# A change to a kernel

A Trainium2 kernel in raw Bass for eight cores. Each change is traced through the code before it is run; then its result is given, and at the end why.

## The inputs

The reference program's inputs, by name, type and shape, before any split over the cores:

~~~text
x: float32 [32, 64, 128]
ctx_1024: float32 [32, 64, 128]
mask_BxS2_bk0: bool [32, 64]
L0_attn_in_proj_w: float32 [128, 512]
L0_attn_conv_w: float32 [256, 1, 3]
L0_attn_conv_b: float32 [256]
L0_attn_x_proj_w: float32 [256, 288]
L0_attn_dt_proj_w: float32 [256, 256]
L0_attn_dt_proj_b: float32 [256]
L0_attn_out_proj_w: float32 [256, 128]
L0_attn_A_log: float32 [256, 16]
L0_attn_D_param: float32 [256]
L0_xattn_Wq: float32 [128, 1024]
L0_xattn_Wkv: float32 [128, 2048]
L0_xattn_Wo: float32 [1024, 128]
L0_xattn_bo: float32 [128]
L0_ffn_gate_w: float32 [128, 8]
L0_ffn_gate_up_w: float32 [8, 128, 512]
L0_ffn_down_w: float32 [8, 256, 128]
L1_attn_Wqkv: float32 [128, 384]
L1_attn_bqkv: float32 [384]
L1_attn_Wproj: float32 [128, 128]
L1_attn_bproj: float32 [128]
L1_xattn_Wq: float32 [128, 128]
L1_xattn_bq: float32 [128]
L1_xattn_Wk: float32 [128, 128]
L1_xattn_bk: float32 [128]
L1_xattn_Wv: float32 [128, 128]
L1_xattn_bv: float32 [128]
L1_xattn_Wo: float32 [128, 128]
L1_xattn_bo: float32 [128]
L1_ffn_Wr: float32 [128, 8]
L1_ffn_br: float32 [8]
L1_ffn_W1: float32 [8, 128, 512]
L1_ffn_b1: float32 [8, 512]
L1_ffn_W2: float32 [8, 512, 128]
L1_ffn_b2: float32 [8, 128]
~~~

## The kernel

This version passes the check below. Parts that the changes do not touch are left out, as marked.

~~~python
from contextlib import ExitStack
import numpy as np
import concourse.bass as bass
from concourse import mybir
F32 = mybir.dt.float32
BF16 = mybir.dt.bfloat16
U8 = mybir.dt.uint8
U32 = mybir.dt.uint32
ALU = mybir.AluOpType
ACT = mybir.ActivationFunctionType
AX = mybir.AxisListType
P = 128
NCORES = 8
BATCH, S, D = 32, 64, 128
GB = BATCH // NCORES
T = GB * S
NP = T // P
HEADS = 16
HP = HEADS // 2
DI = 2 * D
NC = DI // P
N = 16
E = 8
F0, F1 = 256, 512
C0, C1 = F0 // P, F1 // P
HD = D // HEADS
QUAD = 32
HQ = QUAD // HD
NQ = P // QUAD
LN_EPS = 1e-5
NEG = -float(np.finfo(np.float32).max)
FAR = 1e28
PAIR = 2
STEPS = N // PAIR
RING = 3
BANKS = 4
ONES = 6
K_IDENT = 0
K_CAUSAL = K_IDENT + P
K_CAUSAL9 = K_CAUSAL + S
K_COS = K_CAUSAL9 + S
K_SIN = K_COS + S
K_HEAD = K_SIN + S
K_SEL = K_HEAD + HQ
K_IOTA = K_SEL + 2 * N
K_HALF = K_IOTA + E
K_ALL = K_HALF + NP
def shape_constants():
    k = np.zeros((P, K_ALL), np.float32)
    k[:, K_IDENT:K_CAUSAL] = np.eye(P)
    i = (np.arange(P) % S)[:, None]
    j = np.arange(S)[None, :]
    k[:, K_CAUSAL:K_CAUSAL9] = np.where(j > i, np.float32(NEG), np.float32(0))
    k[:, K_CAUSAL9:K_COS] = np.where(j > i, np.float32(-1e9), np.float32(0))
    inv = (np.float32(1) / np.float32(10000) ** (np.arange(0, HD, 2, dtype=np.float32) / np.float32(HD)))
    freq = (np.arange(S, dtype=np.float32)[:, None] * inv[None, :]).astype(np.float32)
    d = np.arange(P) % HD
    k[:, K_COS:K_SIN] = np.cos(freq)[:, d // 2].T
    k[:, K_SIN:K_HEAD] = np.sin(freq)[:, d // 2].T * np.where(d % 2 == 0, -1, 1)[:, None]
    k[:, K_HEAD:K_SEL] = np.where(np.arange(P)[:, None] % QUAD // HD == np.arange(HQ)[None, :], np.float32(HD) ** np.float32(-0.5), 0)
# ... lines 61 to 64 left out
PACKS = {
# ... lines 66 to 75 left out
STREAMS = NP
GATE_SLOT = 4
def bank_slot(m, e):
    return e + 1 if m == 1 and e >= GATE_SLOT else e
def experts(t, m):
    steps = []
    for i in range(E + 2):
        if i < E:
            steps.append(("up", t, m, i))
        if i == 0:
            steps.append(("route", t, m))
        if 1 <= i <= E:
            steps.append(("act", t, m, i - 1))
        if i == 1:
            steps.append(("gates", t, m))
        if m == 1 and i == GATE_SLOT - 1:
            steps.append(("expert_bias", t))
        if i >= 2:
            steps.append(("down", t, m, i - 2))
    return steps
def scan(t):
    steps = [("spread", t, 0)]
    for s in range(STEPS):
        steps += [("decay", t, s)]
        if s % 2 == 0:
            steps.append(("copy_c", t, s // 2))
            if s // 2 + 1 < STEPS // 2:
                steps.append(("spread", t, s // 2 + 1))
        steps += [("scan", t, s), ("weigh", t, s), ("add", t, s)]
    return steps
def attention(t, k):
    inner = [("mask1", t, k), ("max1", t, k), ("probs", t, k), ("values1", t, k), ("turn_out", t, k), ("out1", t, k)]
    return [("scores1", t, k), *inner, ("stats", t, 3 + k), ("norm", t, 3 + k)]
def program(t):
    steps = []
    if t == 1:
        steps += [("keys0", t, u) for u in range(HP // 2)] + [("values_c", t, i) for i in range(2 * NP)] + [("context", t, k) for k in range(2)]
    steps += scan(t) + [("gate_y", t), ("mix", t), ("stats", t, 1), ("norm", t, 1)]
    steps += [("queries0", t), ("scores0", t), ("add_mask", t), ("max0", t), ("shift0", t), ("sum0", t), ("probs", t, 0), ("values0", t), ("out0", t)]
    steps += [("stats", t, 2), ("norm", t, 2)] + experts(t, 0) + [("stats", t, 3), ("norm", t, 3)]
    steps += [("project1", t), ("rotate", t, 1), ("rotate", t, 0)] + attention(t, 1) + [("queries_x", t)] + attention(t, 2) + experts(t, 1)
    return steps
TURNS = {
    "tensor": (
        1, 2, 1, 2, 4, 1, 2, 3, 2, 2, 2, 1, 1, 2, 2, 5, 1, 8, 3, 1, 1, 1, 3, 1, 4, 1, 1, 2,
        1, 1, 1, 2, 2, 2, 3, 2, 1, 1, 1, 5, 2, 2, 1, 3, 4, 1, 3, 3, 1, 1, 1, 1, 2, 1, 8, 1,
        2, 1, 1, 1, 1, 1, 3, 1, 1, 4, 1, 12, 1, 1, 1, 1),
    "scalar": (
        1, 1, 2, 1, 4, 1, 5, 6, 1, 2, 1, 6, 1, 1, 1, 1, 1, 1, 1, 1, 5, 2, 1, 1, 1, 3, 2, 4,
        1, 1, 3, 1, 2, 2, 2, 2, 6, 1, 2, 1, 1, 4, 1, 2, 1, 2, 1, 4),
    "gpsimd": (
        8, 1, 1, 1, 1, 8, 1, 1, 1, 1, 1, 1, 2, 1, 1, 2, 3, 2, 1, 3, 1),
    "vector": (
        6, 1, 1, 3, 1, 2, 1, 1, 2, 1, 1, 6, 2, 4, 2, 4, 6, 2, 2, 1, 3, 2, 2, 2, 1, 1, 1, 1,
        2, 1, 1, 1, 2, 2, 1, 1, 1, 2, 1, 3, 1, 1, 1, 3, 2, 4, 6, 4, 4, 2, 9, 1, 1, 2, 2, 1,
        2, 2, 1, 7, 1, 6, 1, 1, 1, 2, 1, 1),
}
WARM = {
    ("gate_y", 0): 3,
    ("norm", 0, 2): 3,
    ("norm", 0, 5): 1,
    ("norm", 1, 1): 5,
# ... lines 138 to 157 left out
WARM_START, WARM_NORM, WARM_CONV, WARM_DT = 13, 3, 5, 0
WARM_COLUMNS = 512
WARM_BANK = {"gate_y": 0, "queries0": 2, "scores0": 0, "probs": 2, "values0": 0, "out0": 2, "up": 0, "project1": 0, "scores1": 1, "values1": 2,
             "turn_out": 3, "out1": 0, "queries_x": 0}
def run(engine, parts):
    mine = [[step for step in program(t) if step[0] in parts] for t in range(STREAMS)]
    for turn, count in enumerate(TURNS[engine]):
        t = turn % STREAMS
        for name, *args in mine[t][:count]:
            if "keep_warm" in parts:
                parts["keep_warm"](name, *args)
            parts[name](*args)
        del mine[t][:count]
    assert not any(mine), (engine, mine)
def build(nc, a, out):
    with ExitStack() as ctx:
        def sb(name, shape, dt=F32):
            return ctx.enter_context(nc.sbuf_tensor(name, shape, dt))
        def signal(name):
            return ctx.enter_context(nc.semaphore(name))
        def signals(names):
            return [signal(n) for n in names.split()]
        def by_stream(names):
            return [[signal(f"{n}{t}") for t in range(STREAMS)] for n in names.split()]
# ... lines 182 to 188 left out
        kc = w["kc"]
        ident = kc[:, K_IDENT:K_CAUSAL]
# ... lines 191 to 208 left out
        stats = sb("stats", [P, NP, 6])
        mean_var = sb("mean_var", [P, NP, 2])
        var_eps, rstd = sb("var_eps", [P, NP]), sb("rstd", [P, NP])
        xn = sb("xn", [P, NP, D])
        xT, ctxT = sb("xT", [P, T]), sb("ctxT", [P, T])
        a_exp = sb("a_exp", [P, NC, N])
        sel = sb("sel", [96, 2 * N], BF16)
        early = sb("early", [P, 4, NC, T])
        u_conv, d_raw, dt_z, dt_e = (early[:, i] for i in range(4))
        late = sb("late", [P, 2, NC, T])
        delta, du = (late[:, i] for i in range(2))
        u_act, gate_act, y_sum = (sb(n, [P, NC, T]) for n in ("u_act", "gate_act", "y_sum"))
        bc_split, bc_mid = sb("bc_split", [96, T], BF16), sb("bc_mid", [96, T], BF16)
        bc_res = sb("bc_res", [96, T])
        decay = sb("decay", [P, RING, PAIR, NC, P])
        swept = sb("swept", [P, 2, RING, PAIR, NC, P])
        state, weighed = (swept[:, i] for i in range(2))
        c_copy = sb("c_copy", [P, 2, 2 * PAIR, P])
        mask_in, bias0 = sb("mask_in", [P, T], U8), sb("bias0", [P, T])
        QT, KT = (sb(n, [P, HP, T]) for n in ("QT", "KT"))
        OT0 = early.rearrange("p k c t -> p (k c t)").rearrange("p (h t) -> p h t", h=HP)
        V0 = sb("V0", [P, NP, HP * P])
        scores = sb("scores", [P, NP, HEADS * S])
        row_max, row_sum = sb("row_max", [P, NP, HEADS]), sb("row_sum", [P, NP, HEADS])
        probsT = sb("probsT", [P, NP, HP, P])
        q1, kT1 = ([sb(f"{n}{k}", [P, T]) for k in range(2)] for n in ("q1_", "kT1_"))
        Kx = [sb(f"Kx{k}", [P, GB, HQ, S]) for k in range(2)]
        V1 = [sb(f"V1_{k}", [P, GB, HP, 2, HD + 1]) for k in range(2)]
        rot = late.rearrange("p k c (t i) -> p t k c i", t=NP)
        O1 = sb("O1", [P, NP, D])
        O1T = sb("O1T", [P, T])
        logits = sb("logits", [P, NP, E])
        top, top_at = sb("top", [P, NP, 8]), sb("top_at", [P, NP, 8], U32)
        top_atf, top_e, top_w = sb("top_atf", [P, NP, 2]), sb("top_e", [P, NP]), sb("top_w", [P, NP, 2])
        pick = sb("pick", [P, NP, 2, E])
        gate = sb("gate", [P, NP, E])
        gateT = sb("gateT", [E, T])
        gated = sb("gated", [P, NP, RING, C0 * P])
        hidden = swept.rearrange("p k r i c t -> p (k r i c t)").rearrange("p (t r c i) -> p t r c i", t=NP, r=RING, c=C1)
        ps = ctx.enter_context(nc.psum_tensor("ps", [P, 8, 512], F32))
# ... lines 249 to 254 left out
        nz_ready, e_ready, ln_ready, delta_ready = signals("nz_ready e_ready ln_ready delta_ready")
        b_spread, c_spread, c_copied, decay_ready, bu_done, scan_done, hc_done, y_added = by_stream(
            "b_spread c_spread c_copied decay_ready bu_done scan_done hc_done y_added")
        yg_ready, mamba_done, x_mixed = by_stream("yg_ready mamba_done x_mixed")
        k0_done, k0_ready, v0_done, v0_ready, bias0_ready = signals("k0_done k0_ready v0_done v0_ready bias0_ready")
        kx_done, vx_done, kx_lin, kx_wide, vx_ready = signals("kx_done vx_done kx_lin kx_wide vx_ready")
        q0_done, q0_ready, s_done, max_ready, shifted, exp_done, sum_ready, normed = by_stream(
            "q0_done q0_ready s_done max_ready shifted exp_done sum_ready normed")
        pT_done, pT_ready, o_done, o_ready, o1T_done, o1T_ready, attn_done = by_stream("pT_done pT_ready o_done o_ready o1T_done o1T_ready attn_done")
        k1_done, q1_done, v1_done, q1_ready, k1_wide, v1_ready = by_stream("k1_done q1_done v1_done q1_ready k1_wide v1_ready")
        route_done, route_read, top_ready, tope_ready, gate_w = by_stream("route_done route_read top_ready tope_ready gate_w")
        up_done, tanh_done, h0_done, h1_act, h1_dve, down_done, acc_done = by_stream("up_done tanh_done h0_done h1_act h1_dve down_done acc_done")
        gateT_done, gateT_ready, b2_done, b2_added = by_stream("gateT_done gateT_ready b2_done b2_added")
        dve_step = signal("dve_step")
        warm = sb("warm", [P, WARM_COLUMNS], BF16)
        warm_ready = signal("warm_ready")
        block = ctx.enter_context(nc.Block())
        def bank(b, n=512):
            return ps[:, b, 0:n]
        def at(t, i, n=512):
            return ps[:, BANKS * t + i, 0:n]
        def banks(t, i):
            b = BANKS * t + i
            return ps[:, b:b + 2, :].rearrange("p k f -> p (k f)")
        def cols(t):
            return slice(t * P, (t + 1) * P)
        def norm_bank(l):
            return 3 if l == 2 else 1
        def probs_bank(k):
            return 2 if k == 0 else 0
        @block.sync
        def _(sp):
            def load(group):
                sp.dma_start(packs[group][:], a[group]).then_inc(loaded[group], 16)
            sp.dma_start(x_in[:], a["x"]).then_inc(x_loaded, 16)
            load("first")
            load("mamba")
            sp.dma_start(ctx_in[:], a["ctx"]).then_inc(ctx_loaded, 16)
            load("keys0")
            sp.dma_start(mask_in[:], a["mask"].partition_broadcast(P)).then_inc(mask_loaded, 16)
            load("attnx")
            load("attn0")
            load("moe0")
            load("attn1")
            load("moe1")
            sp.dma_start(b_2[:], a["b_2"]).then_inc(b2_loaded, 16)
            for t in range(STREAMS):
                sp.wait_ge(acc_done[t], 2 * E)
                sp.dma_start(out[:, t, :], x_res[:, t, :]).then_inc(x_stored, 16)
            sp.wait_ge(x_stored, 16 * STREAMS)
        @block.tensor
        def _(pe):
            def mm(out_ap, lhsT, rhs, start=True, stop=True):
                return pe.matmul(out_ap, lhsT, rhs, start=start, stop=stop)
            def fill(out_ap, count):
                for _ in range(count):
                    mm(out_ap, warm[:, 0:P], warm[:])
            def keep_warm(name, t, *args):
                count = WARM.get((name, t, *args), 0)
                if count:
                    fill(at(t, norm_bank(args[0]) if name == "norm" else WARM_BANK[name]), count)
            def norm(t, l):
                pe.wait_ge(xn_ready[t], l + 1)
                pe.transpose(at(t, norm_bank(l), P), xn[:, t, :], ident).then_inc(xnT_done[t], 1)
# ... lines 319 to 340 left out
            def turn_ctx():
                pe.wait_ge(ctx_loaded, 16)
                for t in range(STREAMS):
                    ins = pe.transpose(ps[:, 4, t * P:(t + 1) * P], ctx_in[:, t, :], ident)
                ins.then_inc(ctxT_done, 1)
# ... lines 346 to 394 left out
            def add_states(t, s):
                pe.wait_ge(hc_done[t], s + 1)
                for i in range(PAIR):
                    ins = mm(at(t, 3, NC * P), ident, weighed[:, s % RING, i].rearrange("p c t -> p (c t)"), s == 0 and i == 0,
                             s == STEPS - 1 and i == PAIR - 1)
                ins.then_inc(y_added[t], 1)
            def gate_y(t):
                pe.wait_ge(yg_ready[t], 1)
                for c in range(NC):
                    ins = mm(at(t, 2, D), y_sum[:, c, cols(t)], w_out[:, c, :], c == 0, c == NC - 1)
                ins.then_inc(mamba_done[t], 1)
            def queries0(t):
                pe.wait_ge(loaded["attn0"], 16)
                pe.wait_ge(xT_ready[t], 2)
                for u in range(2):
                    for h in range(HP // 2):
                        hp = u * HP // 2 + h
                        ins = mm(at(t, 2 + u)[:, h * P:(h + 1) * P], w_q0[:, hp * P:(hp + 1) * P], xT[:, cols(t)])
                    ins.then_inc(q0_done[t], 1)
            def scores0(t):
                pe.wait_ge(q0_ready[t], 2)
                pe.wait_ge(k0_ready, HP // 2)
                s_ps = banks(t, 0)
                for h in range(HP):
                    for s in range(2):
                        g = 2 * t + s
                        c = (2 * h + s) * S
                        for e in range(2):
                            r = slice(e * S, (e + 1) * S)
                            ins = mm(s_ps[r, c:c + S], QT[r, h, g * S:(g + 1) * S], KT[r, h, g * S:(g + 1) * S])
                ins.then_inc(s_done[t], 1)
            def probs(t, k):
                if k == 0:
                    pe.wait_ge(normed[t], 1)
                else:
                    pe.wait_ge(exp_done[t], k + 1)
                p_ps = banks(t, probs_bank(k))
                for h in range(HP):
                    ins = pe.transpose(p_ps[:, h * P:(h + 1) * P], scores[:, t, h * P:(h + 1) * P], ident)
                ins.then_inc(pT_done[t], 1)
            def values0(t):
                pe.wait_ge(pT_ready[t], 1)
                pe.wait_ge(v0_ready, 2 * NP)
                for h in range(HP):
                    for e in range(2):
# ... lines 440 to 443 left out
                ins.then_inc(o_done[t], 1)
            def out0(t):
                pe.wait_ge(o_ready[t], 1)
                for h in range(HP):
                    ins = mm(at(t, 2, D), OT0[:, h, cols(t)], w_o0[:, h, :], h == 0, h == HP - 1)
                ins.then_inc(attn_done[t], 1)
            def project1(t):
                pe.wait_ge(loaded["attn1"], 16)
                pe.wait_ge(xT_ready[t], 4)
                for c, b, done in ((1, 0, k1_done), (0, 2, q1_done)):
                    mm(at(t, b, P), w_qkv1[:, c * D:(c + 1) * D], xT[:, cols(t)])
                    mm(at(t, b)[:, P:2 * P], w_sw1[:, c * D:(c + 1) * D], xT[:, cols(t)]).then_inc(done[t], 1)
                project_values(BANKS * t + 3, xT, w_qkv1, (2 * t, 2 * t + 1)).then_inc(v1_done[t], 1)
            def queries_x(t):
                pe.wait_ge(xT_ready[t], 5)
                mm(at(t, 0, P), w_qkvx[:, 0:D], xT[:, cols(t)]).then_inc(q1_done[t], 1)
            def scores1(t, k):
                pe.wait_ge(q1_ready[t], k)
                if k == 1:
                    pe.wait_ge(k1_wide[t], 1)
                    pe.wait_ge(v1_ready[t], 1)
                else:
                    pe.wait_ge(kx_wide, 1)
                for s in range(2):
                    g = 2 * t + s
                    for quad in range(NQ):
                        r = slice(quad * QUAD, (quad + 1) * QUAD)
                        ins = mm(at(t, quad, HQ * S)[s * S:(s + 1) * S], q1[k - 1][r, g * S:(g + 1) * S],
                                 Kx[k - 1][r, g].rearrange("p h j -> p (h j)"))
                ins.then_inc(s_done[t], 1)
            def values1(t, k):
                pe.wait_ge(pT_ready[t], k + 1)
                pe.wait_ge(vx_ready, 1)
                f = 2 * (HD + 1)
                for h in range(HP):
                    for s in range(2):
                        ins = mm(at(t, 2)[s * S:(s + 1) * S, h * f:(h + 1) * f], probsT[:, t, h, s * S:(s + 1) * S],
                                 V1[k - 1][:, 2 * t + s, h].rearrange("p e f -> p (e f)"))
                ins.then_inc(o_done[t], 1)
            def turn_out(t, k):
                pe.wait_ge(o_ready[t], k + 1)
                pe.transpose(at(t, 3, P), O1[:, t], ident).then_inc(o1T_done[t], 1)
            def out1(t, k):
                pe.wait_ge(o1T_ready[t], k)
                mm(at(t, 0, D), O1T[:, cols(t)], w[("w_p1", "w_px")[k - 1]]).then_inc(attn_done[t], 1)
            def route(t, m):
                mm(at(t, 3, E), xT[:, cols(t)], w[("w_r0", "w_r1")[m]]).then_inc(route_done[t], 1)
            def slot_free(t, m, slot):
                if slot < RING:
# ... lines 493 to 548 left out
        def _(act):
            def norm(t, l):
                act.wait_ge(xnT_done[t], l + 1)
                act.copy(xT[:, cols(t)], at(t, norm_bank(l), P)).then_inc(xT_ready[t], 1)
            def copy_keys0(_, u):
                act.wait_ge(k0_done, u + 1)
                act.copy(KT[:, 2 * u:2 * u + 2, :].rearrange("p h t -> p (h t)"), bank(5 + u % 3)).then_inc(k0_ready, 1)
# ... lines 556 to 572 left out
            def queries0(t):
                for u in range(2):
                    act.wait_ge(q0_done[t], u + 1)
                    act.mul(QT[:, u * HP // 2:(u + 1) * HP // 2, cols(t)], at(t, 2 + u).rearrange("p (h i) -> p h i", i=P), 0.125).then_inc(q0_ready[t], 1)
            def exps(t, k):
                act.wait_ge(shifted[t], k + 1)
                act.activation(scores[:, t, :], scores[:, t, :], ACT.Exp).then_inc(exp_done[t], 1)
            def probs(t, k):
                act.wait_ge(pT_done[t], k + 1)
                act.copy(probsT[:, t].rearrange("p h q -> p (h q)"), banks(t, probs_bank(k))).then_inc(pT_ready[t], 1)
            def values0(t):
                act.wait_ge(o_done[t], 1)
                act.copy(OT0[:, :, cols(t)].rearrange("p h (s i) -> p s h i", s=2),
                         ps[:, BANKS * t:BANKS * t + 2, :].rearrange("p s (h i) -> p s h i", h=HP)).then_inc(o_ready[t], 1)
            def turn_out(t, k):
                act.wait_ge(o1T_done[t], k)
                act.copy(O1T[:, cols(t)], at(t, 3, P)).then_inc(o1T_ready[t], 1)
            def queries_x(t):
                act.wait_ge(q1_done[t], 2)
                act.activation(q1[1][:, cols(t)], at(t, 0, P), ACT.Identity, bias=w["b_qkx"][:, 0:1]).then_inc(q1_ready[t], 1)
            def gates(t, m):
                act.wait_ge(top_ready[t], m + 1)
                act.activation(top_e[:, t:t + 1], top_e[:, t:t + 1], ACT.Exp).then_inc(tope_ready[t], 1)
# ... lines 596 to 610 left out
            def expert_bias(t):
                act.wait_ge(gateT_done[t], 1)
                act.copy(gateT[:, cols(t)], at(t, GATE_SLOT % RING, P)[0:E]).then_inc(gateT_ready[t], 1)
# ... lines 614 to 636 left out
            act.wait_ge(e_ready, 1)
            act.activation(dt_e, dt_e, ACT.Ln, bias=1.0).then_inc(ln_ready, 1)
            act.activation(a_exp[:, 1], a_neg[:, 1], ACT.Exp).then_inc(a_exp_ready, 1)
            act.wait_ge(delta_ready, 1)
# ... lines 641 to 644 left out
        def _(pool):
            def stats_root(t, l):
                pool.wait_ge(var_ready[t], l + 1)
                pool.tensor_tensor(rstd[:, t:t + 1], var_eps[:, t:t + 1], kc[:, K_HALF + t:K_HALF + t + 1], ALU.pow).then_inc(rstd_ready[t], 1)
            def norm(t, l):
                if l in (1, 3, 4):
                    x, bias, name = {1: (x_mix, "bo0", "attn0"), 3: (x_res, "bo1", "attn1"), 4: (x_res, "box", "attnx")}[l]
                    pool.wait_ge(xn_ready[t], l + 1)
                    pool.wait_ge(loaded[name], 16)
                    pool.tensor_tensor(x[:, t, :], x[:, t, :], w[bias], ALU.add).then_inc(biased[t], 1)
            def weigh(t, s):
                pool.wait_ge(scan_done[t], s + 1)
                pool.wait_ge(c_copied[t], s // 2 + 1)
                if s >= RING:
                    pool.wait_ge(y_added[t], s - RING + 1)
                elif t == 1:
                    pool.wait_ge(y_added[0], STEPS)
                c_rows = c_copy[:, s // 2 % 2, s % 2 * PAIR:(s % 2 + 1) * PAIR].unsqueeze(2).to_broadcast([P, PAIR, NC, P])
                pool.tensor_tensor(weighed[:, s % RING], state[:, s % RING], c_rows, ALU.mult).then_inc(hc_done[t], 1)
            def sum0(t):
                pool.wait_ge(sum_ready[t], 1)
                v = scores[:, t, :].rearrange("p (r j) -> p r j", j=S)
                pool.tensor_tensor(v, v, row_sum[:, t, :].unsqueeze(2).to_broadcast([P, HEADS, S]), ALU.mult).then_inc(normed[t], 1)
            def max1(t, k):
                pool.wait_ge(max_ready[t], k)
                v = scores[:, t, :].rearrange("p (r j) -> p r j", j=S)
                pool.tensor_tensor(v, v, row_max[:, t, :].unsqueeze(2).to_broadcast([P, HEADS, S]), ALU.subtract).then_inc(shifted[t], 1)
            for k in range(2):
                pool.memset(V1[k][:], 0.0).then_inc(ones_set, 1)
            for i, (k, e) in enumerate((k, e) for e in range(2) for k in range(2)):
                pool.wait_ge(ones_set, 2 + i)
                pool.memset(V1[k][e * S:(e + 1) * S, :, :, e, HD:], 1.0).then_inc(ones_set, 1)
            pool.wait_ge(ones_set, ONES)
            pool.wait_ge(loaded["first"], 16)
            for t in range(STREAMS):
                stats_root(t, 0)
            run("gpsimd", {"stats": stats_root, "norm": norm, "weigh": weigh, "sum0": sum0, "max1": max1})
        @block.vector
        def _(dve):
            steps = [0]
            def link(ins):
                steps[0] += 1
                ins.then_inc(dve_step, 1)
                dve.wait_ge(dve_step, steps[0])
            def stats_of(t, l):
                src = (x_in, x_mix)[l] if l < 2 else x_res
                if l == 3:
                    dve.wait_ge(acc_done[t], E)
                link(dve.bn_stats(stats[:, t, :], src[:, t, :]))
                link(dve.bn_aggr(mean_var[:, t, :], stats[:, t, :]))
                dve.tensor_scalar(var_eps[:, t:t + 1], mean_var[:, t, 1:2], LN_EPS, None, ALU.add).then_inc(var_ready[t], 1)
            def norm(t, l):
                src = (x_in, x_mix)[l] if l < 2 else x_res
                dve.wait_ge(rstd_ready[t], l + 1)
                dve.tensor_scalar(xn[:, t, :], src[:, t, :], mean_var[:, t, 0:1], rstd[:, t:t + 1], ALU.subtract, ALU.mult).then_inc(xn_ready[t], 1)
            def scan_step(t, s):
                if s % 2 == 0:
                    dve.wait_ge(b_spread[t], s // 2 + 1)
# ... lines 703 to 705 left out
                dve.tensor_tensor(at(t, 2).rearrange("p (i c t) -> p i c t", i=PAIR, c=NC), du[:, :, cols(t)].unsqueeze(1).to_broadcast([P, PAIR, NC, P]),
                                  b_rows.unsqueeze(2).to_broadcast([P, PAIR, NC, P]), ALU.mult).then_inc(bu_done[t], 1)
                if s >= RING:
                    dve.wait_ge(hc_done[t], s - RING + 1)
                elif t == 1:
                    dve.wait_ge(hc_done[0], STEPS)
                dve.wait_ge(bu_done[t], s + 1)
                dve.wait_ge(decay_ready[t], s + 1)
                dve.tensor_tensor_scan(state[:, s % RING].rearrange("p i c t -> p (i c t)"), decay[:, s % RING].rearrange("p i c t -> p (i c t)"), at(t, 2),
                                       0.0, ALU.mult, ALU.add).then_inc(scan_done[t], 1)
            def context(t, k):
                if k == 0:
                    dve.wait_ge(loaded["attnx"], 16)
                    dve.wait_ge(kx_done, 1)
                    dve.tensor_scalar(kT1[1][:], ps[:, 4, 0:T], w["b_qkx"][:, 1:2], None, ALU.add).then_inc(kx_lin, 1)
                    dve.wait_ge(mask_loaded, 16)
                    link(dve.tensor_scalar(bias0[:], mask_in[:], -NEG, NEG, ALU.mult, ALU.add))
                    b3 = bias0[:].rearrange("p (b j) -> p b j", b=GB)
                    dve.tensor_tensor(b3, b3, kc[:, K_CAUSAL:K_CAUSAL9].unsqueeze(1).to_broadcast([P, GB, S]), ALU.min).then_inc(bias0_ready, 1)
                    dve.wait_ge(kx_lin, 1)
                    widen(1, range(GB)).then_inc(kx_wide, 1)
                else:
                    dve.wait_ge(vx_done, 1)
                    add_values(1, 5, range(GB)).then_inc(vx_ready, 1)
            def widen(k, batches):
                b = slice(batches[0], batches[-1] + 1)
                n = len(batches)
                heads = kc[:, K_HEAD:K_SEL].unsqueeze(1).unsqueeze(3).to_broadcast([P, n, HQ, S])
                keys = kT1[k][:].rearrange("p (b j) -> p b j", b=GB)[:, b].unsqueeze(2).to_broadcast([P, n, HQ, S])
                return dve.tensor_tensor(Kx[k][:, b], keys, heads, ALU.mult)
            def add_values(k, b, batches):
                dve.wait_ge(ones_set, ONES)
                g = slice(batches[0], batches[-1] + 1)
                n = len(batches)
                for e in range(2):
                    r = slice(e * S, (e + 1) * S)
                    bias = w[("bv1", "bvx")[k]][r].rearrange("p (h e d) -> p e h d", h=HP, e=2)[:, e].unsqueeze(1).to_broadcast([S, n, HP, HD])
                    ins = dve.tensor_tensor(V1[k][r, g, :, e, 0:HD], ps[r, b, 0:n * S].rearrange("p (b h d) -> p b h d", b=n, h=HP), bias, ALU.add)
                return ins
            def gate_y(t):
                dve.wait_ge(y_added[t], STEPS)
                y = y_sum[:, :, cols(t)]
                link(dve.tensor_tensor(y, y, at(t, 3, NC * P).rearrange("p (c t) -> p c t", c=NC), ALU.add))
                dve.wait_ge(gate_ready, 1)
                dve.tensor_tensor(y, y, gate_act[:, :, cols(t)], ALU.mult).then_inc(yg_ready[t], 1)
            def mix(t):
                dve.wait_ge(mamba_done[t], 1)
                dve.tensor_tensor(x_mix[:, t, :], x_in[:, t, :], at(t, 2, D), ALU.add).then_inc(x_mixed[t], 1)
                dve.wait_ge(x_mixed[t], 1)
            def rows_of(t):
                return scores[:, t, :].rearrange("p (r j) -> p r j", j=S)
            def add_mask(t):
                dve.wait_ge(s_done[t], 1)
                dve.wait_ge(bias0_ready, 1)
                bias = bias0[:, cols(t)].unsqueeze(1).to_broadcast([P, HP, P])
                link(dve.tensor_tensor(scores[:, t, :].rearrange("p (h j) -> p h j", h=HP), banks(t, 0).rearrange("p (h j) -> p h j", h=HP), bias, ALU.add))
            def max0(t):
                link(dve.reduce_max(row_max[:, t, :], rows_of(t), AX.X))
            def shift0(t):
                dve.tensor_tensor(rows_of(t), rows_of(t), row_max[:, t, :].unsqueeze(2).to_broadcast([P, HEADS, S]), ALU.subtract).then_inc(shifted[t], 1)
            def sum0(t):
                dve.wait_ge(exp_done[t], 1)
                link(dve.reduce_sum(row_sum[:, t, :], rows_of(t), AX.X))
                dve.reciprocal(row_sum[:, t, :], row_sum[:, t, :]).then_inc(sum_ready[t], 1)
            def out0(t):
                dve.wait_ge(attn_done[t], 1)
                dve.wait_ge(biased[t], 1)
                link(dve.tensor_tensor(x_res[:, t, :], x_mix[:, t, :], at(t, 2, D), ALU.add))
            def rotate(t, c):
                cos = kc[:, K_COS:K_SIN].unsqueeze(1).to_broadcast([P, 2, S])
                sin = kc[:, K_SIN:K_HEAD].unsqueeze(1).to_broadcast([P, 2, S])
# ... lines 777 to 784 left out
                    link(turned)
                    widen(0, (2 * t, 2 * t + 1)).then_inc(k1_wide[t], 1)
                else:
                    turned.then_inc(q1_ready[t], 1)
                    dve.wait_ge(v1_done[t], 1)
                    add_values(0, BANKS * t + 3, (2 * t, 2 * t + 1)).then_inc(v1_ready[t], 1)
            def mask1(t, k):
                dve.wait_ge(s_done[t], k + 1)
                column = K_CAUSAL if k == 1 else K_CAUSAL9
                bias = kc[:, column:column + S].unsqueeze(1).unsqueeze(1).to_broadcast([P, NQ, HQ, S])
                s_ps = ps[:, BANKS * t:BANKS * (t + 1), 0:HQ * S].rearrange("p q (h j) -> p q h j", j=S)
                link(dve.tensor_tensor(rows_of(t).rearrange("p (q h) j -> p q h j", q=NQ), s_ps, bias, ALU.add))
            def max1(t, k):
                dve.reduce_max(row_max[:, t, :], rows_of(t), AX.X).then_inc(max_ready[t], 1)
            def values1(t, k):
                dve.wait_ge(o_done[t], k + 1)
                o_ps = at(t, 2, HEADS * (HD + 1)).rearrange("p (h f) -> p h f", h=HEADS)
                link(dve.reciprocal(row_sum[:, t, :], o_ps[:, :, HD]))
                dve.tensor_tensor(O1[:, t].rearrange("p (h d) -> p h d", h=HEADS), o_ps[:, :, 0:HD],
                                  row_sum[:, t, :].unsqueeze(2).to_broadcast([P, HEADS, HD]), ALU.mult).then_inc(o_ready[t], 1)
            def out1(t, k):
                dve.wait_ge(attn_done[t], k + 1)
                dve.wait_ge(biased[t], k + 1)
                link(dve.tensor_tensor(x_res[:, t, :], x_res[:, t, :], at(t, 0, D), ALU.add))
            def route(t, m):
# ... lines 810 to 816 left out
                link(dve.max(top[:, t, :], logits[:, t, :]))
                dve.tensor_tensor(top_e[:, t:t + 1], top[:, t, 1:2], top[:, t, 0:1], ALU.subtract).then_inc(top_ready[t], 1)
                link(dve.max_index(top_at[:, t, :], top[:, t, :], logits[:, t, :]))
                link(dve.tensor_copy(top_atf[:, t, :], top_at[:, t, 0:2]))
            def gates(t, m):
# ... lines 822 to 828 left out
                link(dve.tensor_tensor(pick[:, t], pick[:, t], top_w[:, t, :].unsqueeze(2).to_broadcast([P, 2, E]), ALU.mult))
                dve.tensor_tensor(gate[:, t, :], pick[:, t, 0, :], pick[:, t, 1, :], ALU.add).then_inc(gate_w[t], 1)
            def act_of_expert(t, m, e):
                if m == 0:
                    dve.wait_ge(tanh_done[t], e + 1)
                    g = gated[:, t, e % RING, :]
                    link(dve.scalar_tensor_tensor(g, g, 1.0, at(t, e % RING, C0 * P), ALU.add, ALU.mult))
                    if e >= RING:
                        dve.wait_ge(down_done[t], e - RING + 1)
                    dve.tensor_tensor(hidden[:, t, e % RING, 0:C0, :].rearrange("p c t -> p (c t)"), g, at(t, e % RING)[:, C0 * P:2 * C0 * P],
                                      ALU.mult).then_inc(h0_done[t], 1)
                elif e % 2 == 1:
                    dve.wait_ge(up_done[t], E + e + 1)
                    if e >= RING:
                        dve.wait_ge(down_done[t], E + e - RING + 1)
                    for c in range(C1):
# ... lines 845 to 853 left out
            def down(t, m, e):
# ... lines 855 to 857 left out
                else:
                    dve.wait_ge(acc_done[t], m * E + e)
                dve.scalar_tensor_tensor(x_res[:, t, :], at(t, 3, D), gate[:, t, e:e + 1], x_res[:, t, :], ALU.mult, ALU.add).then_inc(acc_done[t], 1)
            def values_of_context(_, i):
                t, half = divmod(i, 2)
                dve.wait_ge(v0_done, i + 1)
                dve.tensor_copy(V0[:, t, half * 512:(half + 1) * 512], bank(5 + (HP // 2 + i) % 3)).then_inc(v0_ready, 1)
            dve.memset(warm[:], 0.0).then_inc(warm_ready, 1)
            dve.wait_ge(x_loaded, 16)
            for t in range(STREAMS):
                stats_of(t, 0)
            for t in range(STREAMS):
                norm(t, 0)
            dve.wait_ge(loaded["first"], 16)
            link(dve.tensor_copy(sel[:], kc[0:96, K_SEL:K_IOTA]))
            dve.wait_ge(conv_mid, NC)
            for c in range(NC):
                u = u_conv[:, c, :].rearrange("p (b t) -> p b t", b=GB)
                raw = ps[:, 2, c * T:(c + 1) * T].rearrange("p (b t) -> p b t", b=GB)
                link(dve.scalar_tensor_tensor(u[:, :, 1:S], raw[:, :, 0:S - 1], w_conv[:, c, 0:1], u[:, :, 1:S], ALU.mult, ALU.add))
                dve.scalar_tensor_tensor(u[:, :, 0:S - 1], raw[:, :, 1:S], w_conv[:, c, 2:3], u[:, :, 0:S - 1], ALU.mult, ALU.add).then_inc(conv_done, 1)
            dve.wait_ge(loaded["mamba"], 16)
            dve.wait_ge(u_ready, NC)
# ... lines 881 to 886 left out
            link(dve.tensor_copy(bc_mid[64:96, :], bc_res[64:96, :]))
            dve.tensor_tensor(bc_split[64:96, :], bc_res[64:96, :], bc_mid[64:96, :], ALU.subtract).then_inc(split_ready, 1)
            dve.wait_ge(z_ready, NC)
            dve.scalar_tensor_tensor(dt_e, dt_z, -1.0, dt_z, ALU.mult, ALU.min).then_inc(nz_ready, 1)
            dve.wait_ge(ln_ready, 1)
            link(dve.scalar_tensor_tensor(delta, dt_z, 0.0, dt_e, ALU.max, ALU.add))
            link(dve.tensor_tensor(du, delta, u_act[:], ALU.mult))
            dve.memset(delta.rearrange("p c (b t) -> p (c b) t", t=S)[:, :, 0:1], FAR).then_inc(delta_ready, 1)
            dve.wait_ge(a_exp_ready, NC)
            dve.tensor_scalar(a_neg, a_exp[:], -1.0, None, ALU.mult).then_inc(setup, 1)
            run("vector", {"scan": scan_step, "values_c": values_of_context, "context": context, "gate_y": gate_y, "mix": mix, "stats": stats_of, "norm": norm, "add_mask": add_mask, "max0": max0,
                 "shift0": shift0, "sum0": sum0, "out0": out0, "rotate": rotate, "mask1": mask1, "max1": max1, "values1": values1, "out1": out1,
                 "route": route, "gates": gates, "act": act_of_expert, "expert_bias": expert_bias, "down": down})
def pack(v):
    def rows(x):
        return x.reshape(-1, P, x.shape[-1]).transpose(1, 0, 2).reshape(P, -1)
    def column(x):
        return x.reshape(-1, P).T
    def by_expert(x):
        return x.reshape(E, -1, P, x.shape[-1]).transpose(2, 0, 1, 3).reshape(P, -1)
    def repeat(x):
        return np.broadcast_to(x.reshape(1, -1), (P, x.size))
    def swap(x):
        return x.reshape(x.shape[:-1] + (-1, 2))[..., ::-1].reshape(x.shape)
    xp = v["L0_attn_x_proj_w"]
    bc = xp[:, DI:]
    qkv, b_qkv = v["L1_attn_Wqkv"], v["L1_attn_bqkv"]
    parts = {
        "kc": shape_constants(), "w_in": v["L0_attn_in_proj_w"], "w_conv": rows(v["L0_attn_conv_w"].reshape(DI, 3)),
        "b_conv": column(v["L0_attn_conv_b"]), "w_xd": rows(xp[:, 0:DI]), "w_xbc": rows(np.concatenate([bc, bc, bc], 1)),
        "w_dt": rows(v["L0_attn_dt_proj_w"]), "b_dt": column(v["L0_attn_dt_proj_b"]), "a_log": rows(v["L0_attn_A_log"]),
        "d_par": column(v["L0_attn_D_param"]), "w_out": rows(v["L0_attn_out_proj_w"]),
        "w_kv0": v["L0_xattn_Wkv"], "w_q0": v["L0_xattn_Wq"], "w_o0": rows(v["L0_xattn_Wo"]), "bo0": repeat(v["L0_xattn_bo"]),
        "w_r0": v["L0_ffn_gate_w"], "w_gu": by_expert(v["L0_ffn_gate_up_w"]), "w_dn": by_expert(v["L0_ffn_down_w"]),
        "w_qkv1": qkv, "w_sw1": swap(qkv[:, 0:2 * D]), "b_qk1": column(b_qkv[0:2 * D]), "b_sw1": column(swap(b_qkv[0:2 * D])),
        "bv1": repeat(b_qkv[2 * D:]), "w_p1": v["L1_attn_Wproj"], "bo1": repeat(v["L1_attn_bproj"]),
        "w_qkvx": np.concatenate([v["L1_xattn_Wq"], v["L1_xattn_Wk"], v["L1_xattn_Wv"]], 1),
        "b_qkx": np.concatenate([column(v["L1_xattn_bq"]), column(v["L1_xattn_bk"])], 1), "bvx": repeat(v["L1_xattn_bv"]),
        "w_px": v["L1_xattn_Wo"], "box": repeat(v["L1_xattn_bo"]),
        "w_r1": v["L1_ffn_Wr"], "br1": repeat(v["L1_ffn_br"]), "b_1": rows(v["L1_ffn_b1"].reshape(E * C1, P).T),
        "w_1": by_expert(v["L1_ffn_W1"]), "w_2": by_expert(v["L1_ffn_W2"]),
    }
    packed = {name: np.concatenate([parts[n] for n, _ in group], 1) for name, group in PACKS.items()}
    packed["b_2"] = v["L1_ffn_b2"]
    return packed
def tiles(x):
    return np.ascontiguousarray(x.reshape(NP, 2, S, D).transpose(1, 2, 0, 3).reshape(P, NP, D))
def kernel(**inputs):
# ... lines 935 to 944 left out
    aps = {name[3:]: nc.dram_tensor(name, x.shape, mybir.dt.from_np(x.dtype), kind="ExternalInput").ap() for name, x in in_maps[0].items()}
    out = nc.dram_tensor("out_x", (P, NP, D), F32, kind="ExternalOutput").ap()
# ... lines 947 to 951 left out
~~~

## The check

Each version is built for the chip and then run in the instruction-level simulator with its race detector on. The run must end, and the outputs must be finite and agree with the reference within bounds. A version can fail by a data race, a semaphore race, a deadlock, NaN or inf, wrong values, a read of memory that it has not written, or a refusal by the build. The simulator fills memory that was never written with NaN and refuses most reads of bytes that still belong to an earlier tile.

## Change 1, to the kernel above

~~~diff
--- before.py
+++ after.py
@@ -28,7 +28,7 @@
 HQ = QUAD // HD
 NQ = P // QUAD
 LN_EPS = 1e-5
-NEG = -float(np.finfo(np.float32).max)
+NEG = -float(2.0 - 2.0 ** -7) * 2.0 ** 127
 FAR = 1e28
 PAIR = 2
 STEPS = N // PAIR
@@ -37,8 +37,9 @@
 ONES = 6
 K_IDENT = 0
 K_CAUSAL = K_IDENT + P
-K_CAUSAL9 = K_CAUSAL + S
-K_COS = K_CAUSAL9 + S
+K_TURN = K_CAUSAL + S
+K_LATER = K_TURN + P
+K_COS = K_LATER + 2 * S
 K_SIN = K_COS + S
 K_HEAD = K_SIN + S
 K_SEL = K_HEAD + HQ
@@ -50,8 +51,11 @@
     k[:, K_IDENT:K_CAUSAL] = np.eye(P)
     i = (np.arange(P) % S)[:, None]
     j = np.arange(S)[None, :]
-    k[:, K_CAUSAL:K_CAUSAL9] = np.where(j > i, np.float32(NEG), np.float32(0))
-    k[:, K_CAUSAL9:K_COS] = np.where(j > i, np.float32(-1e9), np.float32(0))
+    k[:, K_CAUSAL:K_TURN] = np.where(j > i, np.float32(NEG), np.float32(0))
+    k[:, K_TURN:K_LATER] = np.where(np.arange(P)[None, :] % S == i, 125.0, 0)
+    upper = np.arange(P)[:, None] < S
+    k[:, K_LATER:K_LATER + S] = np.where((j > i) & upper, -2.0 ** 120, 0)
+    k[:, K_LATER + S:K_COS] = np.where(j > i, np.where(upper, -61 * 2.0 ** 17, -9 * 2.0 ** 9), 0)
     inv = (np.float32(1) / np.float32(10000) ** (np.arange(0, HD, 2, dtype=np.float32) / np.float32(HD)))
     freq = (np.arange(S, dtype=np.float32)[:, None] * inv[None, :]).astype(np.float32)
     d = np.arange(P) % HD
@@ -104,14 +108,14 @@
         steps += [("scan", t, s), ("weigh", t, s), ("add", t, s)]
     return steps
 def attention(t, k):
-    inner = [("mask1", t, k), ("max1", t, k), ("probs", t, k), ("values1", t, k), ("turn_out", t, k), ("out1", t, k)]
+    inner = [("max1", t, k), ("probs", t, k), ("values1", t, k), ("turn_out", t, k), ("out1", t, k)]
     return [("scores1", t, k), *inner, ("stats", t, 3 + k), ("norm", t, 3 + k)]
 def program(t):
     steps = []
     if t == 1:
         steps += [("keys0", t, u) for u in range(HP // 2)] + [("values_c", t, i) for i in range(2 * NP)] + [("context", t, k) for k in range(2)]
     steps += scan(t) + [("gate_y", t), ("mix", t), ("stats", t, 1), ("norm", t, 1)]
-    steps += [("queries0", t), ("scores0", t), ("add_mask", t), ("max0", t), ("shift0", t), ("sum0", t), ("probs", t, 0), ("values0", t), ("out0", t)]
+    steps += [("queries0", t), ("scores0", t), ("max0", t), ("shift0", t), ("sum0", t), ("probs", t, 0), ("values0", t), ("out0", t)]
     steps += [("stats", t, 2), ("norm", t, 2)] + experts(t, 0) + [("stats", t, 3), ("norm", t, 3)]
     steps += [("project1", t), ("rotate", t, 1), ("rotate", t, 0)] + attention(t, 1) + [("queries_x", t)] + attention(t, 2) + experts(t, 1)
     return steps
@@ -213,6 +217,8 @@
         xT, ctxT = sb("xT", [P, T]), sb("ctxT", [P, T])
         a_exp = sb("a_exp", [P, NC, N])
         sel = sb("sel", [96, 2 * N], BF16)
+        ident16 = sb("ident16", [P, P], BF16)
+        turn16 = sb("turn16", [P, P + 2 * S], BF16)
         early = sb("early", [P, 4, NC, T])
         u_conv, d_raw, dt_z, dt_e = (early[:, i] for i in range(4))
         late = sb("late", [P, 2, NC, T])
@@ -224,7 +230,8 @@
         swept = sb("swept", [P, 2, RING, PAIR, NC, P])
         state, weighed = (swept[:, i] for i in range(2))
         c_copy = sb("c_copy", [P, 2, 2 * PAIR, P])
-        mask_in, bias0 = sb("mask_in", [P, T], U8), sb("bias0", [P, T])
+        mask_in, bias0 = sb("mask_in", [P, T], U8), sb("bias0", [P, T], BF16)
+        causal16 = sb("causal16", [P, S], BF16)
         QT, KT = (sb(n, [P, HP, T]) for n in ("QT", "KT"))
         OT0 = early.rearrange("p k c t -> p (k c t)").rearrange("p (h t) -> p h t", h=HP)
         V0 = sb("V0", [P, NP, HP * P])
@@ -258,8 +265,8 @@
         yg_ready, mamba_done, x_mixed = by_stream("yg_ready mamba_done x_mixed")
         k0_done, k0_ready, v0_done, v0_ready, bias0_ready = signals("k0_done k0_ready v0_done v0_ready bias0_ready")
         kx_done, vx_done, kx_lin, kx_wide, vx_ready = signals("kx_done vx_done kx_lin kx_wide vx_ready")
-        q0_done, q0_ready, s_done, max_ready, shifted, exp_done, sum_ready, normed = by_stream(
-            "q0_done q0_ready s_done max_ready shifted exp_done sum_ready normed")
+        q0_done, q0_ready, s_done, shifted, exp_done, sum_ready, normed = by_stream(
+            "q0_done q0_ready s_done shifted exp_done sum_ready normed")
         pT_done, pT_ready, o_done, o_ready, o1T_done, o1T_ready, attn_done = by_stream("pT_done pT_ready o_done o_ready o1T_done o1T_ready attn_done")
         k1_done, q1_done, v1_done, q1_ready, k1_wide, v1_ready = by_stream("k1_done q1_done v1_done q1_ready k1_wide v1_ready")
         route_done, route_read, top_ready, tope_ready, gate_w = by_stream("route_done route_read top_ready tope_ready gate_w")
@@ -414,14 +421,17 @@
             def scores0(t):
                 pe.wait_ge(q0_ready[t], 2)
                 pe.wait_ge(k0_ready, HP // 2)
+                pe.wait_ge(bias0_ready, 1)
                 s_ps = banks(t, 0)
+                for u in range(2):
+                    mm(at(t, u), ident16[:], bias0[:, cols(t)].unsqueeze(1).to_broadcast([P, HP // 2, P]), stop=False)
                 for h in range(HP):
                     for s in range(2):
                         g = 2 * t + s
                         c = (2 * h + s) * S
                         for e in range(2):
                             r = slice(e * S, (e + 1) * S)
-                            ins = mm(s_ps[r, c:c + S], QT[r, h, g * S:(g + 1) * S], KT[r, h, g * S:(g + 1) * S])
+                            ins = mm(s_ps[r, c:c + S], QT[r, h, g * S:(g + 1) * S], KT[r, h, g * S:(g + 1) * S], start=False)
                 ins.then_inc(s_done[t], 1)
             def probs(t, k):
                 if k == 0:
@@ -464,12 +474,15 @@
                     pe.wait_ge(v1_ready[t], 1)
                 else:
                     pe.wait_ge(kx_wide, 1)
+                later = turn16[:, P + (k - 1) * S:P + k * S].unsqueeze(1).to_broadcast([P, HQ, S])
+                for quad in range(NQ):
+                    mm(at(t, quad, HQ * S), turn16[:, 0:P], later, stop=False)
                 for s in range(2):
                     g = 2 * t + s
                     for quad in range(NQ):
                         r = slice(quad * QUAD, (quad + 1) * QUAD)
                         ins = mm(at(t, quad, HQ * S)[s * S:(s + 1) * S], q1[k - 1][r, g * S:(g + 1) * S],
-                                 Kx[k - 1][r, g].rearrange("p h j -> p (h j)"))
+                                 Kx[k - 1][r, g].rearrange("p h j -> p (h j)"), start=False)
                 ins.then_inc(s_done[t], 1)
             def values1(t, k):
                 pe.wait_ge(pT_ready[t], k + 1)
@@ -665,10 +678,6 @@
                 pool.wait_ge(sum_ready[t], 1)
                 v = scores[:, t, :].rearrange("p (r j) -> p r j", j=S)
                 pool.tensor_tensor(v, v, row_sum[:, t, :].unsqueeze(2).to_broadcast([P, HEADS, S]), ALU.mult).then_inc(normed[t], 1)
-            def max1(t, k):
-                pool.wait_ge(max_ready[t], k)
-                v = scores[:, t, :].rearrange("p (r j) -> p r j", j=S)
-                pool.tensor_tensor(v, v, row_max[:, t, :].unsqueeze(2).to_broadcast([P, HEADS, S]), ALU.subtract).then_inc(shifted[t], 1)
             for k in range(2):
                 pool.memset(V1[k][:], 0.0).then_inc(ones_set, 1)
             for i, (k, e) in enumerate((k, e) for e in range(2) for k in range(2)):
@@ -678,7 +687,7 @@
             pool.wait_ge(loaded["first"], 16)
             for t in range(STREAMS):
                 stats_root(t, 0)
-            run("gpsimd", {"stats": stats_root, "norm": norm, "weigh": weigh, "sum0": sum0, "max1": max1})
+            run("gpsimd", {"stats": stats_root, "norm": norm, "weigh": weigh, "sum0": sum0})
         @block.vector
         def _(dve):
             steps = [0]
@@ -721,7 +730,7 @@
                     dve.wait_ge(mask_loaded, 16)
                     link(dve.tensor_scalar(bias0[:], mask_in[:], -NEG, NEG, ALU.mult, ALU.add))
                     b3 = bias0[:].rearrange("p (b j) -> p b j", b=GB)
-                    dve.tensor_tensor(b3, b3, kc[:, K_CAUSAL:K_CAUSAL9].unsqueeze(1).to_broadcast([P, GB, S]), ALU.min).then_inc(bias0_ready, 1)
+                    dve.tensor_tensor(b3, b3, causal16[:].unsqueeze(1).to_broadcast([P, GB, S]), ALU.min).then_inc(bias0_ready, 1)
                     dve.wait_ge(kx_lin, 1)
                     widen(1, range(GB)).then_inc(kx_wide, 1)
                 else:
@@ -754,15 +763,12 @@
                 dve.wait_ge(x_mixed[t], 1)
             def rows_of(t):
                 return scores[:, t, :].rearrange("p (r j) -> p r j", j=S)
-            def add_mask(t):
+            def max0(t):
                 dve.wait_ge(s_done[t], 1)
-                dve.wait_ge(bias0_ready, 1)
-                bias = bias0[:, cols(t)].unsqueeze(1).to_broadcast([P, HP, P])
-                link(dve.tensor_tensor(scores[:, t, :].rearrange("p (h j) -> p h j", h=HP), banks(t, 0).rearrange("p (h j) -> p h j", h=HP), bias, ALU.add))
-            def max0(t):
-                link(dve.reduce_max(row_max[:, t, :], rows_of(t), AX.X))
+                link(dve.reduce_max(row_max[:, t, :], banks(t, 0).rearrange("p (r j) -> p r j", j=S), AX.X))
             def shift0(t):
-                dve.tensor_tensor(rows_of(t), rows_of(t), row_max[:, t, :].unsqueeze(2).to_broadcast([P, HEADS, S]), ALU.subtract).then_inc(shifted[t], 1)
+                dve.tensor_tensor(rows_of(t), banks(t, 0).rearrange("p (r j) -> p r j", j=S), row_max[:, t, :].unsqueeze(2).to_broadcast([P, HEADS, S]),
+                                  ALU.subtract).then_inc(shifted[t], 1)
             def sum0(t):
                 dve.wait_ge(exp_done[t], 1)
                 link(dve.reduce_sum(row_sum[:, t, :], rows_of(t), AX.X))
@@ -788,14 +794,13 @@
                     turned.then_inc(q1_ready[t], 1)
                     dve.wait_ge(v1_done[t], 1)
                     add_values(0, BANKS * t + 3, (2 * t, 2 * t + 1)).then_inc(v1_ready[t], 1)
-            def mask1(t, k):
+            def max1(t, k):
                 dve.wait_ge(s_done[t], k + 1)
-                column = K_CAUSAL if k == 1 else K_CAUSAL9
-                bias = kc[:, column:column + S].unsqueeze(1).unsqueeze(1).to_broadcast([P, NQ, HQ, S])
                 s_ps = ps[:, BANKS * t:BANKS * (t + 1), 0:HQ * S].rearrange("p q (h j) -> p q h j", j=S)
-                link(dve.tensor_tensor(rows_of(t).rearrange("p (q h) j -> p q h j", q=NQ), s_ps, bias, ALU.add))
-            def max1(t, k):
-                dve.reduce_max(row_max[:, t, :], rows_of(t), AX.X).then_inc(max_ready[t], 1)
+                top_of = row_max[:, t, :].rearrange("p (q h) -> p q h", q=NQ)
+                link(dve.reduce_max(top_of, s_ps, AX.X))
+                dve.tensor_tensor(rows_of(t).rearrange("p (q h) j -> p q h j", q=NQ), s_ps, top_of.unsqueeze(3).to_broadcast([P, NQ, HQ, S]),
+                                  ALU.subtract).then_inc(shifted[t], 1)
             def values1(t, k):
                 dve.wait_ge(o_done[t], k + 1)
                 o_ps = at(t, 2, HEADS * (HD + 1)).rearrange("p (h f) -> p h f", h=HEADS)
@@ -869,7 +874,10 @@
             for t in range(STREAMS):
                 norm(t, 0)
             dve.wait_ge(loaded["first"], 16)
-            link(dve.tensor_copy(sel[:], kc[0:96, K_SEL:K_IOTA]))
+            dve.tensor_copy(sel[:], kc[0:96, K_SEL:K_IOTA])
+            dve.tensor_copy(ident16[:], ident)
+            dve.tensor_copy(causal16[:], kc[:, K_CAUSAL:K_TURN])
+            link(dve.tensor_copy(turn16[:], kc[:, K_TURN:K_COS]))
             dve.wait_ge(conv_mid, NC)
             for c in range(NC):
                 u = u_conv[:, c, :].rearrange("p (b t) -> p b t", b=GB)
@@ -894,8 +902,8 @@
             dve.memset(delta.rearrange("p c (b t) -> p (c b) t", t=S)[:, :, 0:1], FAR).then_inc(delta_ready, 1)
             dve.wait_ge(a_exp_ready, NC)
             dve.tensor_scalar(a_neg, a_exp[:], -1.0, None, ALU.mult).then_inc(setup, 1)
-            run("vector", {"scan": scan_step, "values_c": values_of_context, "context": context, "gate_y": gate_y, "mix": mix, "stats": stats_of, "norm": norm, "add_mask": add_mask, "max0": max0,
-                 "shift0": shift0, "sum0": sum0, "out0": out0, "rotate": rotate, "mask1": mask1, "max1": max1, "values1": values1, "out1": out1,
+            run("vector", {"scan": scan_step, "values_c": values_of_context, "context": context, "gate_y": gate_y, "mix": mix, "stats": stats_of, "norm": norm, "max0": max0,
+                 "shift0": shift0, "sum0": sum0, "out0": out0, "rotate": rotate, "max1": max1, "values1": values1, "out1": out1,
                  "route": route, "gates": gates, "act": act_of_expert, "expert_bias": expert_bias, "down": down})
 def pack(v):
     def rows(x):
~~~

### Trace

1. Hunks in order.
- `NEG` becomes -(2-2^-7)·2^127.
- `K_CAUSAL9` goes; `K_TURN` (128 columns) and `K_LATER` (2·64) come into `kc`, filled in `shape_constants`.
- `mask1` and `add_mask` leave `attention` and `program`.
- New SBUF: `ident16`, `turn16`, `causal16`; `bias0` becomes BF16.
- Semaphore `max_ready` goes (two streams).
- `scores0` and `scores1` first write the mask by matmul, then accumulate with `start=False`.
- gpsimd loses `max1`.
- `context` takes the minimum with `causal16`.
- `max0`, `shift0`, `max1` read PSUM.
- Setup copies fill the bf16 constants.
- The vector parts lose two names. `TURNS` appears in no hunk.

2. Are the mask values right? `NEG` is the largest finite bf16, so `bias0` holds it exactly, and identity times it is finite. For k=1, 125·(-2^120) is about -1.66e38, finite, and only upper rows add it. For k=2, 61·2^17 + 9·2^9 = 7995392 + 4608 = 8000000, times 125 is 1e9. Output row m collects p = m%64 and m%64+64, hence query i = m%64. Values are right.

3. Are the new operands written first? `turn16[:, 0:P]` is `kc[:, K_TURN:K_LATER]`, and the next 2·64 columns are the two masks, so the slices for k=1 and k=2 fit. The copies stand after `dve.wait_ge(loaded["first"], 16)`. Only the last is wrapped in `link`. The sel, ident16 and causal16 copies precede it in the strict FIFO the Trainium skill (PSUM page) gives VectorE. That page gives queue order; how far ahead of an earlier op's last write the next may run is another matter, the VectorE page warning of a stale tail with no semaphore. Here the neighbours do not read one another, and consumers come many linked operations later: `scores0` waits `bias0_ready`, `scores1` waits `k1_wide` or `kx_wide`. No unwritten read.

4. Accumulation: `mm(at(t, u), ident16[:], ..., stop=False)` has start true and covers 512 columns by 128 partitions in banks 0 and 1. The Trainium skill (PSUM page) says the first flag clears the bits of that bank and overwrites, and later matmuls without it add. Each score block then adds once. In `scores1`, four start matmuls cover 256 columns of the four banks before the quad matmuls. By those flags the sums are correct. The output is 2-D and the moving operand a 3-D broadcast with 4·128 = 512 elements; the element counts agree, and the skill does not say how a builder compares dims.

5. PSUM reuse: `max0` and `shift0` now both read banks 0 and 1. The matmuls of `values0` there stand behind `pe.wait_ge(pT_ready[t], 1)`, hence behind `probs`, `normed`, exps and `shifted`. For k≥1, `probs` waits `exp_done[t] >= k+1`, which follows `shifted`, incremented by the second read. These waits cover the new reads.

6. Do counts survive the removal of `max_ready`? `shifted[t]` was incremented by vector once and by gpsimd for k=1 and 2; now vector gives all three. `act.wait_ge(shifted[t], k + 1)` still matches. No wait on `max_ready` remains in printed lines.

7. Space: `kc` grows 192·4 = 768, `ident16` 256, `turn16` 512, `causal16` 128, `bias0` shrinks 512; net +1152 bytes. Packs inferred from `pack` are 22872 columns (91488 bytes) plus `b_2` 512. Printed work tensors come to 116408. With four 1 KiB x/ctx buffers in the unseen lines and 128 bytes allowed for the rest there, the old total is 212632 and the new 213784, against 208 KiB = 212992. That is near enough to be a real risk, but those unseen allocations may alias and the skill gives the limit as approximate. Not settled.

8. The removed steps change how `run` cuts its lists. It takes `mine[t][:count]` from an unchanged `TURNS`. Do the vector counts still match the program? Old stream 0 had 72 vector steps and the even counts sum to 72; old stream 1 had 78 and the odd counts sum to 78. The new lists have 69 and 75. The slices still empty them, so the assert holds, but the boundaries shift.

9. New vector list of stream 1: values_c 1-4, context 5-6, scan 7-14, gate_y 15, mix 16, stats 17, norm 18, max0 19, shift0 20, sum0 21, out0 22. Odd counts 1,3,2,1,1,6,4 sum to 18 by turn 13; turn 15 has 4, so it runs 19 to 22, ending with `out0(1)`. In the passing list, 19-22 were add_mask, max0, shift0, sum0, and out0 came in turn 17.

10. New vector list of stream 0: norm1 is 12, max0 13, shift0 14, sum0 15, out0 16, stats2 17, norm2 18. Even counts 6,1,1,1,2,1,2,2 sum to 16 by turn 14. So `norm(0, 2)` falls in turn 16, after vector `out0(1)`.

11. What must tensor do for `out0(1)`? Its steps are spread, add, gate_y, norm, queries0 and so on, plus keys0, values_c and context for stream 1. Counting spread 4, add 8 and the rest gives 70 and 80, matching the sums of its even and odd counts, so the membership of the left-out `run` call is confirmed by the count.

12. Tensor stream 0: add7 is 12, gate_y 13, norm1 14, queries0 15, scores0 16, probs 17, values0 18, out0 19, norm2 20. Even sums reach 16 at turn 16, 19 at turn 18 and 20 at turn 20. Stream 1: norm1 24, queries0 25, scores0 26, probs 27, values0 28, out0 29. Odd sums reach 26 at turn 17, 27 at 19, 28 at 21, 29 at 23. So tensor runs norm(0,2) in turn 20 and out0(1) in turn 23.

13. Does vector turn 14 already stop? Vector `out0(0)` needs tensor turn 18, behind turn 17, which needs vector gate_y and norm1 of stream 1, both in turn 13. No cycle through those two.

14. Turn 15 next. Vector `dve.wait_ge(attn_done[1], 1)` needs tensor out0(1) in turn 23. Tensor must first pass `pe.wait_ge(xn_ready[t], l + 1)` in turn 20, with t=0 and l=2, needing 3. Setup and norm1 give 2; the third comes from vector norm(0,2) in turn 16, behind the blocked wait. Each engine waits on the other, and no other printed line increments either semaphore.

15. gpsimd's shorter list also shifts, but the cycle already stands without it. Ranking: the vector/tensor cycle stands in the turn order whatever the schedule; the space overflow would come earlier but rests on unseen allocations. The forecast is a deadlock around `out0` of stream 1.

Verdict before the run: it deadlocks (chance of passing: 4 in 100).

### Result

The version was refused by the build.

~~~text
AssertionError: ran out of SBUF while allocating tensor warm (dt.bfloat16[128, 512]); need 1024B, have 0B (base=229344, top=229344)
  line 955, in kernel: build(nc, aps, out)
  line 276, in build: warm = sb("warm", [P, WARM_COLUMNS], BF16)
  line 179, in sb: return ctx.enter_context(nc.sbuf_tensor(name, shape, dt))
~~~

## Why change 1 failed

Another version passed the same check. Against the failing version (the hunks that bear on the fault; 3 others are left out):

~~~diff
--- before.py
+++ after.py
@@ -121,18 +121,18 @@
     return steps
 TURNS = {
     "tensor": (
-        1, 2, 1, 2, 4, 1, 2, 3, 2, 2, 2, 1, 1, 2, 2, 5, 1, 8, 3, 1, 1, 1, 3, 1, 4, 1, 1, 2,
-        1, 1, 1, 2, 2, 2, 3, 2, 1, 1, 1, 5, 2, 2, 1, 3, 4, 1, 3, 3, 1, 1, 1, 1, 2, 1, 8, 1,
-        2, 1, 1, 1, 1, 1, 3, 1, 1, 4, 1, 12, 1, 1, 1, 1),
+        0, 2, 1, 2, 4, 2, 2, 1, 2, 3, 3, 1, 1, 3, 1, 1, 1, 3, 1, 8, 3, 1, 1, 1, 3, 1, 4, 1,
+        2, 3, 1, 1, 3, 1, 2, 1, 1, 3, 1, 6, 2, 2, 1, 3, 4, 1, 3, 3, 1, 1, 1, 1, 2, 1, 6, 1,
+        2, 1, 1, 1, 1, 1, 3, 1, 2, 9, 1, 1, 1, 6, 1, 1, 1, 1),
     "scalar": (
-        1, 1, 2, 1, 4, 1, 5, 6, 1, 2, 1, 6, 1, 1, 1, 1, 1, 1, 1, 1, 5, 2, 1, 1, 1, 3, 2, 4,
-        1, 1, 3, 1, 2, 2, 2, 2, 6, 1, 2, 1, 1, 4, 1, 2, 1, 2, 1, 4),
+        2, 1, 2, 1, 3, 2, 5, 7, 1, 2, 1, 3, 1, 2, 1, 1, 1, 1, 1, 1, 4, 1, 2, 3, 1, 1, 2, 5,
+        1, 1, 2, 1, 3, 1, 1, 1, 1, 1, 1, 1, 4, 1, 1, 1, 2, 1, 1, 2, 1, 2, 1, 7, 1),
     "gpsimd": (
-        8, 1, 1, 1, 1, 8, 1, 1, 1, 1, 1, 1, 2, 1, 1, 2, 3, 2, 1, 3, 1),
+        9, 3, 1, 7, 1, 1, 1, 1, 3, 3, 2, 2, 1, 2, 1),
     "vector": (
-        6, 1, 1, 3, 1, 2, 1, 1, 2, 1, 1, 6, 2, 4, 2, 4, 6, 2, 2, 1, 3, 2, 2, 2, 1, 1, 1, 1,
-        2, 1, 1, 1, 2, 2, 1, 1, 1, 2, 1, 3, 1, 1, 1, 3, 2, 4, 6, 4, 4, 2, 9, 1, 1, 2, 2, 1,
-        2, 2, 1, 7, 1, 6, 1, 1, 1, 2, 1, 1),
+        5, 2, 1, 1, 1, 1, 1, 2, 1, 1, 2, 2, 1, 5, 2, 4, 1, 3, 6, 2, 2, 1, 5, 4, 3, 1, 2, 1,
+        1, 1, 1, 2, 1, 1, 1, 2, 1, 4, 1, 1, 1, 3, 1, 3, 5, 4, 4, 1, 7, 1, 2, 2, 2, 1, 2, 2,
+        1, 1, 1, 7, 1, 1, 1, 6, 1, 1, 1, 1),
 }
 WARM = {
     ("gate_y", 0): 3,
@@ -242,8 +242,8 @@
         Kx = [sb(f"Kx{k}", [P, GB, HQ, S]) for k in range(2)]
         V1 = [sb(f"V1_{k}", [P, GB, HP, 2, HD + 1]) for k in range(2)]
         rot = late.rearrange("p k c (t i) -> p t k c i", t=NP)
-        O1 = sb("O1", [P, NP, D])
-        O1T = sb("O1T", [P, T])
+        O1 = xn
+        O1T = xT
         logits = sb("logits", [P, NP, E])
         top, top_at = sb("top", [P, NP, 8]), sb("top_at", [P, NP, 8], U32)
         top_atf, top_e, top_w = sb("top_atf", [P, NP, 2]), sb("top_e", [P, NP]), sb("top_w", [P, NP, 2])
~~~

The build ran out of SBUF at `warm = sb("warm", [P, WARM_COLUMNS], BF16)`: 512 bf16 columns need 1024 bytes per partition, and base already equals top at 229344.

The change adds 192 columns to `kc` (`K_TURN` 128 and `K_LATER` 128, less the 64 of `K_CAUSAL9`), 768 bytes. `ident16` adds 256, `turn16` 512 and `causal16` 128, while `bias0` in BF16 gives back 512. The net growth is 1152 bytes. If no other allocation changed and no rounding intervened, the earlier kernel reached `warm` at 228192 and ended at 229216, 128 bytes below the top. The new bytes use up exactly the room that `warm` had.

The deciding rule comes from the message: an allocation must fit below top. `warm` is unchanged; in the earlier kernel it fitted because the constants and `bias0` took 1152 bytes less.

In the repair `O1 = xn` and `O1T = xT` drop two allocations of 1024 bytes each. By the same arithmetic `warm` then ends at 228320, leaving 1024 bytes. That cures the shortage, since the buffers share bytes and nothing is switched off.

On a chip. The build refuses this version, so no program exists and nothing reaches a chip.

The trace in hindsight. Step 7 went wrong. It got the growth of 1152 right and put the new total at 213784 against 212992, 792 bytes over, yet ended "Not settled", because the unseen buffers "may alias". Step 15 then ranked a run-time deadlock first, though a build refusal precedes any run. Its own sum should have led the forecast: the printed work tensors do recount to 116408, and aliasing was supposed without support. Assuming a 16 KiB reserve below top, the message implies 212960 usable and 213984 needed, so the sum was 200 bytes short, likely from rounding or unseen lines.

The cycle of steps 8 to 14 recounts correctly: with the old `TURNS`, vector `out0(1)` comes in turn 15, before `norm(0, 2)` in turn 16, while tensor needs that norm in turn 20, before its `out0(1)` in turn 23. Step 14's closing claim is false, though: the printed tensor `out1` also increments `attn_done`. That line comes after `out0` in the same tensor queue, so the cycle stands. It was not run. The passing version lacks it: its new `TURNS` puts vector `norm(0, 2)` in turn 18 and `out0(1)` in turn 19.

To carry over. When a change adds constants and buffers to a kernel whose SBUF is almost full, sum the net growth and the total first. A sum that already exceeds the limit should rank above any fault that needs the program to run.
